# A change to a kernel

A Trainium2 kernel in Tile for eight cores. Each change is traced through the code before it is run; then its result is given, and at the end why.

## The inputs

From the reference program:

~~~python
kernel_name = 'mk_adaln_d1_jaxref_r8_658952'
_drawn_inputs = setup_float32
def setup_float32(seed: int=0):
    np.random.seed(seed)
    _w = jnp.asarray
    def _L0_attn_setup():
        import jax, jax.numpy as jnp
        import numpy as np
        D = 128
        key = jax.random.key(0)
        k0, k1, k2, k3 = jax.random.split(key, 4)
        x = jax.random.normal(k0, (4, 256, D), dtype=jnp.float32)
        Wk = jax.random.normal(k1, (D, D), dtype=jnp.float32) * 0.02
        Wq = jax.random.normal(k2, (D, D), dtype=jnp.float32) * 0.02
        Wv = jax.random.normal(k3, (D, D), dtype=jnp.float32) * 0.02
        return {'x': x, 'Wk': Wk, 'Wq': Wq, 'Wv': Wv}
    _L0_attn_in = _L0_attn_setup()
    def _L0_ffn_setup():
        import jax, jax.numpy as jnp
        import numpy as np
        B, S, H, E, K = (2, 128, 128, 8, 2)
        F = 4 * H
        key = jax.random.key(0)
        ks = jax.random.split(key, 8)
        std = 0.02
        return {'x': jax.random.normal(ks[0], (B, S, H), jnp.float32), 'gate_w': jax.random.normal(ks[1], (E, H), jnp.float32) * (std / np.sqrt(H)), 'gate_bias': jnp.zeros((E,), jnp.float32), 'Wu': jax.random.normal(ks[2], (E, F, H), jnp.float32) * std, 'bu': jnp.zeros((E, F), jnp.float32), 'Wd': jax.random.normal(ks[3], (E, H, F), jnp.float32) * std, 'bd': jnp.zeros((E, H), jnp.float32), 'sWu': jax.random.normal(ks[4], (F, H), jnp.float32) * std, 'sbu': jnp.zeros((F,), jnp.float32), 'sWd': jax.random.normal(ks[5], (H, F), jnp.float32) * std, 'sbd': jnp.zeros((H,), jnp.float32)}
    _L0_ffn_in = _L0_ffn_setup()
    _L0_c = _w((lambda *s: np.random.randn(*s).astype(np.float32) * 0.05)(2, 128))
    _L0_wmod = _w((lambda *s: np.random.randn(*s).astype(np.float32) * 0.05)(128, 6 * 128) * 128 ** (-0.5))
    _d = {'L0_attn_x': _L0_attn_in['x'], 'L0_attn_Wk': _L0_attn_in['Wk'], 'L0_attn_Wq': _L0_attn_in['Wq'], 'L0_attn_Wv': _L0_attn_in['Wv'], 'L0_ffn_gate_w': _L0_ffn_in['gate_w'], 'L0_ffn_gate_bias': _L0_ffn_in['gate_bias'], 'L0_ffn_Wu': _L0_ffn_in['Wu'], 'L0_ffn_bu': _L0_ffn_in['bu'], 'L0_ffn_Wd': _L0_ffn_in['Wd'], 'L0_ffn_bd': _L0_ffn_in['bd'], 'L0_ffn_sWu': _L0_ffn_in['sWu'], 'L0_ffn_sbu': _L0_ffn_in['sbu'], 'L0_ffn_sWd': _L0_ffn_in['sWd'], 'L0_ffn_sbd': _L0_ffn_in['sbd'], 'L0_c': _L0_c, 'L0_wmod': _L0_wmod}
    _x0 = _d['L0_attn_x']
    _d['L0_attn_x'] = jax.random.normal(jax.random.fold_in(jax.random.key(0), 1), (2, 2048, 128), dtype=_x0.dtype)
    del _x0
    return _d
def setup_float32(seed=0):
    import zlib
    import numpy as np
    out = dict(_drawn_inputs(seed))
    spreads = {'L0_ffn_gate_bias': (0.0, 0.352),
     'L0_ffn_bu': (0.0, 0.8),
     'L0_ffn_bd': (0.0, 0.467),
     'L0_ffn_sbu': (0.0, 0.8),
     'L0_ffn_sbd': (0.0, 2.0)}
    factors = {'L0_attn_Wk': 8.0,
     'L0_attn_Wq': 8.0,
     'L0_attn_Wv': 8.0,
     'L0_ffn_gate_w': 5.202,
     'L0_ffn_Wu': 6.016,
     'L0_ffn_Wd': 5.437,
     'L0_ffn_sWu': 8.0,
     'L0_ffn_sWd': 8.0,
     'L0_c': 2.695,
     'L0_wmod': 2.765}
    for name, (base, spread) in spreads.items():
        noise = np.random.default_rng([zlib.crc32(name.encode()), seed]).standard_normal(out[name].shape)
        drawn = base * np.exp(spread * noise) if base else spread * noise
        out[name] = jnp.asarray(drawn.astype(out[name].dtype))
    for name, factor in factors.items():
        out[name] = (out[name] * factor).astype(out[name].dtype)
    return out
def setup_inputs():
    return {k: jnp.asarray(v).astype(jnp.bfloat16) for k, v in setup_float32(0).items()}
~~~

## The kernel

This version passes the check below.

~~~python
import numpy as np
import ml_dtypes
import concourse.bass as bass
from concourse import mybir
from concourse.libnrt import PhysicalAddress, get_dma_mask_from_physical, logical_to_physical_core_id
from contextlib import ExitStack
BF = mybir.dt.bfloat16
F32 = mybir.dt.float32
I32 = mybir.dt.int32
ALU = mybir.AluOpType
ACTF = mybir.ActivationFunctionType
AX = mybir.AxisListType
NEG = -1e30
def input_shard_spec():
    eight = ("core_a", "core_b", "hbm")
    return {
        "L0_attn_x": ("core_a", None, None),
        "L0_c": ("core_a", None),
        "L0_ffn_Wu": (eight, None, None),
        "L0_ffn_Wd": (eight, None, None),
    }
def _mask_table():
    def tok(i):
        return 256 * (i // 2) + 2 * np.arange(128) + (i % 2)
    t = np.zeros((4, 2, 128, 4, 128), np.float32)
    for j in range(4):
        q = tok(j)
        for i in range(4):
            bad = tok(i)[:, None] > q[None, :]
            t[j, 0, :, i, :] = np.where(bad, NEG, 0.0)
            t[j, 1, :, i, :] = np.where(bad.T, NEG, 0.0)
    return t.reshape(4, 2, 128, 512).astype(ml_dtypes.bfloat16)
def kernel(tc, ins, outs):
    nc = tc.nc
    x = ins["L0_attn_x"][0]
    out = outs[0]
    G8 = [list(range(8))]
    masks = nc.inline_tensor(_mask_table(), name="mask_table")
    with ExitStack() as es:
        cp = es.enter_context(tc.tile_pool(name="cp", bufs=1))
        wp = es.enter_context(tc.tile_pool(name="wp", bufs=3))
        psA = es.enter_context(tc.psum_pool(name="psA", bufs=3))
        psB = es.enter_context(tc.psum_pool(name="psB", bufs=3))
        psO = es.enter_context(tc.psum_pool(name="psO", bufs=2))
        ET = mybir.EngineType
        ALL = {ET.PE, ET.Activation, ET.DVE, ET.Pool, ET.SP}
        manual = ExitStack()
        manual.enter_context(tc.manual_schedule(engines=ALL))
        ident = cp.tile([128, 128], BF, name="ident")
        nc.gpsimd.memset(ident[:], 0.0)
        nc.gpsimd.affine_select(
            out=ident[:], in_=ident[:], compare_op=ALU.not_equal, fill=1.0, base=0,
            pattern=[[-1, 128]], channel_multiplier=1,
        )
        epsT = cp.tile([128, 1], F32, name="epsT")
        nc.gpsimd.memset(epsT[:], 1e-5)
        identP = cp.tile([128, 128], BF, name="identP")
        nc.gpsimd.tensor_scalar(identP[:], ident[:], -1.0 / 128.0, None, ALU.add)
        cT = cp.tile([128, 1], BF, name="cT")
        xg = [cp.tile([128, 4, 128], BF, name=f"xg{g}") for g in range(4)]
        wmod = cp.tile([128, 768], BF, name="wmod")
        wqkv = cp.tile([128, 3, 128], BF, name="wqkv")
        def load_x(eng, g):
            eng.dma_start(
                out=xg[g][:].rearrange("p (b u) d -> p b u d", u=2),
                in_=x[512 * g : 512 * (g + 1), :].rearrange("(b p u) d -> p b u d", p=128, u=2),
            )
        nc.scalar.preload_act_table_set("natural_log_exp_and_others")
        nc.scalar.dma_start(out=cT[:], in_=ins["L0_c"].rearrange("o d -> d o"))
        nc.scalar.dma_start(out=wmod[:, 0:256], in_=ins["L0_wmod"][:, 0:256])
        nc.scalar.dma_start(out=wqkv[:, 0], in_=ins["L0_attn_Wq"][:, :])
        pid = nc.sync.partition_id()
        jp = pid % 4
        xqb = cp.tile([128, 4, 128], BF, name="xqb")
        nc.sync.dma_start(
            out=xqb[:],
            in_=x[:, :].rearrange("(s b p u) d -> b u p s d", s=4, b=2, u=2)[bass.ds(jp // 2, 1), bass.ds(jp % 2, 1)].rearrange(
                "b u p s d -> (b u p) s d"
            ),
        )
        nc.sync.dma_start(out=wqkv[:, 1], in_=ins["L0_attn_Wk"][:, :])
        load_x(nc.sync, 0)
        nc.sync.dma_start(out=wmod[:, 256:768], in_=ins["L0_wmod"][:, 256:768])
        load_x(nc.sync, 1)
        mk = cp.tile([128, 512], BF, name="mk")
        nc.sync.dma_start(out=mk[:], in_=masks[bass.ds(jp, 1), 0, :, :].rearrange("o p f -> (o p) f"))
        load_x(nc.sync, 2)
        load_x(nc.sync, 3)
        swun = cp.tile([128, 4, 128], BF, name="swun")
        nc.sync.dma_start(out=swun[:], in_=ins["L0_ffn_sWu"][:, :].rearrange("(n p) d -> p n d", p=128))
        swdn = cp.tile([128, 512], BF, name="swdn")
        nc.sync.dma_start(out=swdn[:], in_=ins["L0_ffn_sWd"][:, :])
        mk7 = cp.tile([128, 7, 512], BF, name="mk7")
        nc.sync.dma_start(out=mk7[:, 3], in_=masks[bass.ds(jp, 1), 1, :, :].rearrange("o p f -> (o p) f"))
        nc.gpsimd.dma_start(out=wqkv[:, 2], in_=ins["L0_attn_Wv"][:, :])
        wun = cp.tile([128, 4, 128], BF, name="wun")
        nc.gpsimd.dma_start(out=wun[:], in_=ins["L0_ffn_Wu"][0].rearrange("(n p) d -> p n d", p=128))
        wdn = cp.tile([128, 512], BF, name="wdn")
        nc.gpsimd.dma_start(out=wdn[:], in_=ins["L0_ffn_Wd"][0])
        misc = cp.tile([44, 128], BF, name="misc")
        nc.gpsimd.dma_start(out=misc[0:32, :], in_=ins["L0_ffn_bu"][:, :].rearrange("e (n p) -> (e n) p", p=128))
        nc.gpsimd.dma_start(out=misc[32:36, :], in_=ins["L0_ffn_sbu"][:].rearrange("(n p) -> n p", p=128))
        nc.gpsimd.dma_start(out=misc[36:44, :], in_=ins["L0_ffn_gate_w"][:, :])
        bd9 = cp.tile([9, 128], BF, name="bd9")
        nc.gpsimd.dma_start(out=bd9[0:8, :], in_=ins["L0_ffn_bd"][:, :])
        nc.gpsimd.dma_start(out=bd9[8:9, :], in_=ins["L0_ffn_sbd"][:].unsqueeze(0))
        gbias = cp.tile([128, 8], BF, name="gbias")
        nc.gpsimd.dma_start(out=gbias[:], in_=ins["L0_ffn_gate_bias"][:].unsqueeze(0).to_broadcast([128, 8]))
        ident32 = cp.tile([128, 128], F32, name="ident32")
        nc.gpsimd.tensor_copy(ident32[:], ident[:])
        wt = cp.tile([128, 4, 9], F32, name="wt")
        nc.gpsimd.memset(wt[:, :, 8:9], 0.1)
        def stats(src, pairs, name):
            t = cp.tile([128, pairs, 6], F32, name=f"st_{name}")
            for b in range(pairs):
                nc.vector.bn_stats(t[:, b], src(b).rearrange("p u d -> p d u"))
            return t
        def rstd(t, pairs, name):
            r = cp.tile([128, pairs, 2], F32, name=f"rs_{name}")
            nc.scalar.activation(r[:], t[:, :, 2::3], ACTF.Ln, scale=1.0 / 128.0, bias=epsT[:])
            nc.scalar.activation(r[:], r[:], ACTF.Exp, scale=-0.5)
            return r
        def normalise(eng, dst, src, st, rs, i):
            b, u = divmod(i, 2)
            eng.tensor_scalar(dst, src, st[:, b, 1 + 3 * u : 2 + 3 * u], rs[:, b, u : u + 1], ALU.subtract, ALU.mult)
        wz = cp.tile([128, 512], BF, name="wz")
        nc.vector.memset(wz[:], 0.0)
        pwarm = [psA.tile([128, 512], F32, name="pwarm", tag="a")]
        def warm(n, w=128):
            for _ in range(n):
                nc.tensor.matmul(pwarm[0][:, 0:w], lhsT=wz[:, 0:128], rhs=wz[:, 0:w], start=True, stop=True)
        xT = [cp.tile([128, 512], BF, name=f"xT{g}") for g in range(4)]
        V = [cp.tile([128, 4, 129], BF, name=f"V{g}") for g in range(4)]
        for g in range(4):
            nc.vector.memset(V[g][:, :, 128:129], 1.0)
        st = [None] * 4
        rs = [None] * 4
        def kstats(g):
            st[g] = stats(lambda b: xg[g][:, 2 * b : 2 * b + 2, :], 2, f"k{g}")
        def tr4(src):
            pz = psB.tile([128, 512], BF, name="pz", tag="b")
            for i in range(4):
                nc.tensor.transpose(pz[:, i * 128 : (i + 1) * 128], src[:, i], ident[:])
            return pz
        def trw(up, dn, pool=psB, tag="b"):
            pt = pool.tile([128, 1024], BF, name="pt", tag=tag)
            for n in range(4):
                nc.tensor.transpose(pt[:, n * 128 : (n + 1) * 128], up[:, n, :], ident[:])
            for n in range(4):
                nc.tensor.transpose(pt[:, 512 + n * 128 : 512 + (n + 1) * 128], dn[:, n * 128 : (n + 1) * 128], ident[:])
            return pt
        ee = cp.tile([128, 3], F32, name="ee")
        warm(7, 512)
        nc.scalar.activation(ee[:, 0:1], cT[:], ACTF.Exp, scale=-1.0)
        nc.vector.tensor_scalar(ee[:, 1:2], ee[:, 0:1], 1.0, None, ALU.add)
        nc.vector.reciprocal(ee[:, 2:3], ee[:, 1:2])
        sc = cp.tile([128, 1], BF, name="sc")
        nc.vector.tensor_tensor(sc[:], ee[:, 2:3], cT[:], ALU.mult)
        sc2 = cp.tile([128, 128], BF, name="sc2")
        nc.vector.tensor_scalar(sc2[:], sc[:].to_broadcast([128, 128]), 2.0, None, ALU.mult)
        pc = psB.tile([128, 8], F32, name="pc", tag="b")
        for n, idx in enumerate((1, 0)):
            nc.tensor.matmul(pc[:, n : n + 1], lhsT=wmod[:, idx * 128 : (idx + 1) * 128], rhs=sc[:], start=True, stop=True)
        mods = cp.tile([128, 4], F32, name="mods")
        nc.vector.tensor_scalar(mods[:, 0:1], pc[:, 0:1], 1.0, None, ALU.add)
        nc.vector.tensor_copy(mods[:, 1:2], pc[:, 1:2])
        stq = stats(lambda b: xqb[:, 2 * b : 2 * b + 2, :], 2, "q")
        warm(3, 512)
        TP = cp.tile([128, 128], BF, name="TP")
        nc.vector.tensor_scalar(TP[:], identP[:], mods[:, 0:1], None, ALU.mult)
        sab = cp.tile([128, 128], BF, name="sab")
        nc.vector.tensor_copy(sab[:], mods[:, 1:2].to_broadcast([128, 128]))
        rsq = rstd(stq, 2, "q")
        pw = psB.tile([128, 512], F32, name="pw", tag="b")
        nc.tensor.matmul(pw[:, 0:128], lhsT=wqkv[:, 0], rhs=TP[:], start=True, stop=True)
        nc.tensor.matmul(pw[:, 128:256], lhsT=wqkv[:, 1], rhs=TP[:], start=True, stop=True)
        nc.tensor.matmul(pw[:, 256:257], lhsT=wqkv[:, 0], rhs=sab[:, 0:1], start=True, stop=True)
        AA = cp.tile([128, 257], BF, name="AA")
        nc.scalar.copy(AA[:], pw[:, 0:257])
        gab = cp.tile([128, 256], F32, name="gab")
        gsg = cp.tile([128, 256], F32, name="gsg")
        ga2 = cp.tile([128, 256], F32, name="ga2")
        pzx0 = psA.tile([128, 512], BF, name="pzx0", tag="a")
        for i in range(4):
            nc.tensor.transpose(pzx0[:, i * 128 : (i + 1) * 128], xg[0][:, i], ident[:])
        pM = psB.tile([128, 132], F32, name="pM", tag="b")
        nc.tensor.matmul(pM[:, 0:128], lhsT=AA[:, 0:128], rhs=AA[:, 128:256], start=True, stop=True)
        nc.tensor.matmul(pM[:, 128:129], lhsT=AA[:, 128:256], rhs=AA[:, 256:257], start=True, stop=True)
        M = cp.tile([128, 128], BF, name="M")
        m0 = cp.tile([128, 1], F32, name="m0")
        zq = cp.tile([128, 4, 128], BF, name="zq")
        for i in range(4):
            r = rsq[:, i // 2, i % 2 : i % 2 + 1]
            nc.vector.tensor_scalar(zq[:, i], xqb[:, i], r, None, ALU.mult)
        nc.scalar.copy(xT[0][:], pzx0[:])
        nc.scalar.mul(M[:], pM[:, 0:128], 1.0 / np.sqrt(128.0))
        nc.scalar.mul(m0[:], pM[:, 128:129], 1.0 / np.sqrt(128.0))
        pzq = []
        for h in range(2):
            pz = psB.tile([128, 256], BF, name="pzq", tag="b")
            for k in range(2):
                nc.tensor.transpose(pz[:, k * 128 : (k + 1) * 128], zq[:, 2 * h + k], ident[:])
            pzq.append(pz)
        ptm = trw(wun, wdn, psO, "o")
        mine = cp.tile([128, 1024], BF, name="mine")
        zqT = cp.tile([128, 512], BF, name="zqT")
        nc.vector.tensor_copy(zqT[:, 0:256], pzq[0][:])
        nc.scalar.copy(zqT[:, 256:512], pzq[1][:])
        kstats(0)
        G = cp.tile([128, 512], BF, name="G")
        pG = [psA.tile([128, 256], F32, name="pG0", tag="a"), psB.tile([128, 256], F32, name="pG1", tag="b")]
        for h in range(2):
            nc.tensor.matmul(pG[h][:], lhsT=M[:], rhs=zqT[:, 256 * h : 256 * (h + 1)], start=True, stop=True)
        nc.vector.tensor_scalar(G[:, 0:256], pG[0][:], m0[:], None, ALU.add)
        nc.scalar.activation(G[:, 256:512], pG[1][:], ACTF.Identity, bias=m0[:])
        pg = psO.tile([128, 264], F32, name="pg", tag="o")
        nc.tensor.matmul(pg[:, 0:128], lhsT=sc2[:], rhs=wmod[:, 256:384], start=True, stop=True)
        nc.tensor.matmul(pg[:, 128:256], lhsT=sc2[:], rhs=wmod[:, 640:768], start=True, stop=True)
        for n, idx in ((256, 3), (257, 4)):
            nc.tensor.matmul(pg[:, n : n + 1], lhsT=wmod[:, idx * 128 : (idx + 1) * 128], rhs=sc[:], start=True, stop=True)
        pwv = psB.tile([128, 256], F32, name="pwv", tag="b")
        nc.tensor.matmul(pwv[:, 0:128], lhsT=TP[:], rhs=wqkv[:, 2], start=True, stop=True)
        nc.tensor.matmul(pwv[:, 128:256], lhsT=sab[:], rhs=wqkv[:, 2], start=True, stop=True)
        warm(1, 512)
        pgs = cp.tile([128, 256], F32, name="pgs")
        nc.vector.tensor_copy(pgs[:], pg[:, 0:256])
        rs[0] = rstd(st[0], 2, "k0")
        mT = cp.tile([128, 44], F32, name="mT")
        nc.vector.scalar_tensor_tensor(ga2[:, 0:128], pgs[:, 0:128], -1.0, pgs[:, 0:128], ALU.mult, ALU.max)
        nc.vector.tensor_scalar(gsg[:, 0:128], pgs[:, 0:128], 0.0, 0.5, ALU.is_ge, ALU.subtract)
        kstats(1)
        nc.vector.scalar_tensor_tensor(gab[:, 0:128], ga2[:, 0:128], 0.5, gsg[:, 0:128], ALU.max, ALU.mult)
        nc.vector.tensor_scalar(mods[:, 3:4], pg[:, 257:258], 1.0, None, ALU.add)
        nc.vector.tensor_copy(mods[:, 2:3], pg[:, 256:257])
        gbB = cp.tile([128, 128], BF, name="gbB")
        WV = cp.tile([128, 128], BF, name="WV")
        nc.vector.tensor_tensor(WV[:], pwv[:, 0:128], gab[:, 0:128], ALU.mult)
        cst = cp.tile([128, 128], F32, name="cst")
        nc.vector.tensor_tensor(cst[:], pwv[:, 128:256], gab[:, 0:128], ALU.mult)
        every = cp.tile([128, 8, 1024], BF, name="every")
        xqc = cp.tile([128, 4, 128], F32, name="xqc")
        def values(g):
            pv_ = psB.tile([128, 4, 128], F32, name="pv_", tag="b")
            for i in range(4):
                nc.tensor.matmul(pv_[:, i], lhsT=xT[g][:, i * 128 : (i + 1) * 128], rhs=WV[:], start=True, stop=True)
            return pv_
        def values_out(g, pv_):
            nc.vector.tensor_tensor(
                V[g][:, :, 0:128], pv_[:], rs[g][:].rearrange("p b u -> p (b u)").unsqueeze(2).to_broadcast([128, 4, 128]), ALU.mult
            )
        poA = psO.tile([128, 3, 129], F32, name="poA", tag="o")
        poB = psO.tile([128, 1, 129], F32, name="poB", tag="o")
        def scores(ps, g, i, W):
            blk = slice(i * 128, (i + 1) * 128)
            if g in (0, 3):
                nc.tensor.matmul(ps[:, 0:128], lhsT=ident[:], rhs=mk[:, blk], start=True, stop=False)
                nc.tensor.matmul(ps[:, 0:128], lhsT=xT[g][:, blk], rhs=G[:, g * 128 : (g + 1) * 128], start=False, stop=True)
                if g == 0:
                    nc.tensor.matmul(ps[:, 128:W], lhsT=xT[g][:, blk], rhs=G[:, 128:512], start=True, stop=True)
            else:
                nc.tensor.matmul(ps[:, 0:W], lhsT=xT[g][:, blk], rhs=G[:, g * 128 : 512], start=True, stop=True)
        def pv(g, i, pT):
            for s in list(range(g + 1, 4)) + [g]:
                po, c = (poA if s < 3 else poB), s % 3
                first = (g, i) == (0, 0) and s in (1, 3)
                last = (g, i, s) in ((2, 3, 2), (3, 3, 3))
                nc.tensor.matmul(
                    po[:, c], lhsT=pT[:, (s - g) * 128 : (s - g + 1) * 128], rhs=V[g][:, i], start=first, stop=last,
                )
        h2T = cp.tile([128, 512], BF, name="h2T")
        h2T32 = cp.tile([128, 512], F32, name="h2T32")
        x2 = cp.tile([128, 4, 128], F32, name="x2")
        lg = cp.tile([128, 4, 8], F32, name="lg")
        rl = cp.tile([128, 4], F32, name="rl")
        bad = cp.tile([128, 4], BF, name="bad")
        good = cp.tile([128, 4], F32, name="good")
        nbad = cp.tile([1, 1], I32, name="nbad")
        onesc = cp.tile([128, 1], BF, name="onesc")
        nc.vector.memset(onesc[:], 1.0)
        def check(po, h):
            sl = slice(3 * h, 3 + h)
            nc.vector.tensor_scalar(good[:, sl], po[:, :, 128], 1e-30, None, ALU.is_ge)
            yield
            nc.vector.scalar_tensor_tensor(good[:, sl], po[:, :, 128], 1e30, good[:, sl], ALU.is_le, ALU.mult)
            yield
        def after(po, h):
            sl = slice(3 * h, 3 + h)
            nc.vector.reciprocal(rl[:, sl], po[:, :, 128])
            yield
            for s in range(3 * h, 3 + h):
                nc.vector.scalar_tensor_tensor(x2[:, s], po[:, s % 3, 0:128], rl[:, s : s + 1], xqc[:, s], ALU.mult, ALU.add)
            sl = slice(2 * h, 2 * h + 2)
            yield
            st2 = stats(lambda b: x2[:, sl, :], 1, f"x2{h}")
            yield
            rs2 = rstd(st2, 1, f"x2{h}")
            if h == 1:
                nc.scalar.preload_act_table_set("gelu_and_others")
            yield
            z2 = cp.tile([128, 2, 128], F32, name=f"zz{h}")
            for k in range(2):
                normalise(nc.vector, z2[:, k], x2[:, 2 * h + k], st2, rs2, k)
                yield
            for k in range(2):
                c = 256 * h + 128 * k
                nc.tensor.transpose(pzz[0][:, c : c + 128], z2[:, k], ident32[:])
            yield
        def h2_bf16():
            nc.scalar.activation(h2T[:], pzz[0][:], ACTF.Identity, scale=mods[:, 3:4], bias=mods[:, 2:3])
        def h2_f32(h):
            c = slice(256 * h, 256 * h + 256)
            nc.vector.tensor_scalar(h2T32[:, c], pzz[0][:, c], mods[:, 3:4], mods[:, 2:3], ALU.mult, ALU.add)
        def gate(h):
            sl = slice(2 * h, 2 * h + 2)
            pl = psB.tile([128, 2, 8], F32, name="pl", tag="b")
            for k in range(2):
                s = 2 * h + k
                nc.tensor.matmul(pl[:, k], lhsT=h2T32[:, 128 * s : 128 * (s + 1)], rhs=mT[:, 36:44], start=True, stop=True)
            nc.vector.tensor_tensor(lg[:, sl], pl[:], gbias[:].unsqueeze(1).to_broadcast([128, 2, 8]), ALU.add)
            for k in range(2):
                nc.vector.max(m8[:, 2 * h + k], lg[:, 2 * h + k])
        m8 = cp.tile([128, 4, 8], F32, name="m8")
        dum = cp.tile([128, 1], F32, name="dum")
        shw = cp.tile([128, 1024], BF, name="shw")
        mk01 = cp.tile([128, 512], BF, name="mk01")
        nc.vector.tensor_scalar(mk01[:], mk[:], -1.0, None, ALU.is_ge)
        full = [cp.tile([128, 8, 128], BF, name=f"full{s}") for s in range(4)]
        units = [(g, i) for g in range(4) for i in range(4)]
        pss = {}
        pts = {}
        def unit_scores(n):
            g, i = units[n]
            pss[n] = psA.tile([128, 512], F32, name="ps", tag="a")
            scores(pss[n], g, i, 128 * (4 - g))
        def unit_exp(n):
            g, i = units[n]
            W = 128 * (4 - g)
            pts[n] = wp.tile([128, 512], BF, name="pT", tag="pT", bufs=8)
            nc.scalar.activation(pts[n][:, 0:W], pss[n][:, 0:W], ACTF.Exp, scale=rs[g][:, i // 2, i % 2 : i % 2 + 1])
            if g in (1, 2):
                (nc.gpsimd if n < 10 else nc.vector).tensor_tensor(pts[n][:, 0:128], pts[n][:, 0:128], mk01[:, i * 128 : (i + 1) * 128], ALU.mult)
        def unit_pv(n):
            pv(*units[n], pts[n])
        def unit(n, *pvs):
            if n < 16:
                unit_scores(n)
                unit_exp(n)
            for m in pvs:
                unit_pv(m)
        def scale_wd(W):
            Wv = W.rearrange("p (n h) -> p n h", h=128)
            nc.gpsimd.tensor_tensor(Wv, Wv, gbB[:].unsqueeze(1).to_broadcast([128, 4, 128]), ALU.mult)
        A = after(poA, 0)
        B = after(poB, 1)
        unit(0)
        pz1 = tr4(xg[1])
        unit(1)
        nc.scalar.copy(mine[:, 0:512], ptm[:, 0:512])
        nc.vector.tensor_copy(xT[1][:], pz1[:])
        unit(2)
        nc.scalar.copy(mine[:, 512:1024], ptm[:, 512:1024])
        gather = ExitStack()
        cc = gather.enter_context(tc.collective(replica_groups=G8, shared_outs=[every[:]], sems=1))
        inc = cc.remote_dma_broadcast_einops(every[:], mine[:], remote_sem=cc.sems[0], repeat="R p f -> S p R f")
        for s in range(4):
            nc.gpsimd.tensor_tensor(xqc[:, s], xqb[:, s], cst[:], ALU.add)
        unit(3)
        rs[1] = rstd(st[1], 2, "k1")
        pv0 = values(0)
        values_out(0, pv0)
        pv1 = values(1)
        unit(4)
        kstats(2)
        values_out(1, pv1)
        pz2_ = tr4(xg[2])
        rs[2] = rstd(st[2], 2, "k2")
        unit(16, 0)
        unit(5, 1, 2)
        nc.vector.tensor_copy(xT[2][:], pz2_[:])
        kstats(3)
        unit(6, 3)
        pv2 = values(2)
        values_out(2, pv2)
        rs[3] = rstd(st[3], 2, "k3")
        unit(7, 4)
        pz3 = tr4(xg[3])
        nc.vector.tensor_copy(xT[3][:], pz3[:])
        unit(8, 5)
        unit(9, 6)
        pm = psB.tile([128, 48], BF, name="pm", tag="b")
        nc.tensor.transpose(pm[:, 0:44], misc[0:44, :], ident[0:44, 0:44])
        nc.vector.tensor_copy(mT[:], pm[:, 0:44])
        pv3 = values(3)
        values_out(3, pv3)
        unit(10, 7)
        unit(11, 8)
        unit(12, 9)
        unit(13, 10, 11)
        CA = check(poA, 0)
        CB = check(poB, 1)
        next(A)
        next(CA)
        next(A)
        next(A)
        unit(14, 12)
        unit(15)
        pts_ = trw(swun, swdn)
        unit(16, 13, 14, 15)
        nc.scalar.copy(shw[:, 0:512], pts_[:, 0:512])
        nc.scalar.mul(shw[:, 512:1024], pts_[:, 512:1024], 0.1)
        next(A)
        next(B)
        next(CB)
        next(B)
        next(CA)
        next(B)
        next(CB)
        next(A)
        next(A)
        nc.vector.tensor_scalar(bad[:], good[:], -1.0, 1.0, ALU.mult, ALU.add)
        pwarm[0] = psA.tile([128, 512], F32, name="pwarm", tag="a")
        warm(8, 512)
        pzz = [psB.tile([128, 512], F32, name="pzz", tag="b")]
        next(A)
        next(B)
        next(B)
        next(B)
        pn = psB.tile([1, 4], F32, name="pn", tag="b")
        nc.tensor.matmul(pn[:], lhsT=onesc[:], rhs=bad[:], start=True, stop=True)
        nc.vector.tensor_reduce(nbad[:], pn[:], AX.X, ALU.max)
        next(B)
        h2_bf16()
        nc.gpsimd.tensor_scalar(gsg[:, 128:256], pgs[:, 128:256], 0.0, 0.5, ALU.is_ge, ALU.subtract)
        nc.gpsimd.tensor_tensor(ga2[:, 128:256], pgs[:, 128:256], gsg[:, 128:256], ALU.mult)
        nc.gpsimd.tensor_scalar(ga2[:, 128:256], ga2[:, 128:256], 0.25, 2.0, ALU.max, ALU.mult)
        nc.gpsimd.tensor_tensor(gbB[:], ga2[:, 128:256], gsg[:, 128:256], ALU.mult)
        nc.gpsimd.tensor_tensor(bd9[:], bd9[:], gbB[0:9, :], ALU.mult)
        scale_wd(shw[:, 512:1024])
        cc.wait_inc(cc.sems[0], inc, acquire=[every[:]])
        gather.close()
        for e in range(8):
            scale_wd(every[:, e, 512:1024])
        for f in full:
            nc.gpsimd.memset(f[:], 0.0)
        manual.close()
        def slow():
            zfT = []
            for g in range(4):
                zf = wp.tile([128, 4, 128], BF, name="zf", tag="zf")
                for i in range(4):
                    normalise(nc.vector, zf[:, i], xg[g][:, i], st[g], rs[g], i)
                pz = tr4(zf)
                t = cp.tile([128, 512], BF, name=f"zfT{g}")
                nc.vector.tensor_copy(t[:], pz[:])
                zfT.append(t)
            nc.gpsimd.memset(mk7[:, 0:3], 0.0)
            nc.gpsimd.memset(mk7[:, 4:7], NEG)
            mk7f = mk7[:].rearrange("p n k -> p (n k)")
            x2f = x2[:].rearrange("p s d -> p (s d)")
            xqf = xqc[:].rearrange("p s d -> p (s d)")
            with tc.For_i(0, 4) as s:
                mx = wp.tile([128, 4], F32, name="mx", tag="mx")
                pss = []
                for g in range(4):
                    ps = (psA if g < 3 else psB).tile([128, 512], F32, name="ps", tag="a" if g < 3 else "b")
                    nc.tensor.matmul(ps[:], lhsT=G[:, bass.ds(s * 128, 128)], rhs=zfT[g][:], start=True, stop=True)
                    sm_ = wp.tile([128, 512], F32, name="sm_", tag="sm_", bufs=4)
                    nc.vector.tensor_tensor(sm_[:], ps[:], mk7f[:, bass.ds((g + 3) * 512 - s * 512, 512)], ALU.add)
                    nc.vector.reduce_max(mx[:, g : g + 1], sm_[:], AX.X)
                    pss.append(sm_)
                negm = wp.tile([128, 1], F32, name="negm", tag="negm")
                nc.vector.tensor_reduce(negm[:], mx[:], AX.X, ALU.max, negate=True)
                po = psO.tile([128, 129], F32, name="po", tag="o")
                for g in range(4):
                    p = wp.tile([128, 512], BF, name="pT", tag="pT", bufs=8)
                    nc.scalar.activation(p[:], pss[g][:], ACTF.Exp, bias=negm[:])
                    pt = psB.tile([128, 512], BF, name="ptt", tag="b")
                    for i in range(4):
                        nc.tensor.transpose(pt[:, i * 128 : (i + 1) * 128], p[:, i * 128 : (i + 1) * 128], ident[:])
                    pT = wp.tile([128, 512], BF, name="pT", tag="pT", bufs=8)
                    nc.vector.tensor_copy(pT[:], pt[:])
                    for i in range(4):
                        nc.tensor.matmul(po[:], lhsT=pT[:, i * 128 : (i + 1) * 128], rhs=V[g][:, i], start=(g == 0 and i == 0), stop=(g == 3 and i == 3))
                r = wp.tile([128, 1], F32, name="r1", tag="r1")
                nc.vector.reciprocal(r[:], po[:, 128:129])
                nc.vector.scalar_tensor_tensor(
                    x2f[:, bass.ds(s * 128, 128)], po[:, 0:128], r[:], xqf[:, bass.ds(s * 128, 128)], ALU.mult, ALU.add
                )
                xs = x2f[:, bass.ds(s * 128, 128)]
                st2 = wp.tile([128, 1, 6], F32, name="sst", tag="sst")
                nc.vector.bn_stats(st2[:, 0], xs.unsqueeze(1).to_broadcast([128, 2, 128]).rearrange("p u d -> p d u"))
                rs2 = rstd(st2, 1, "slow")
                z2 = wp.tile([128, 128], F32, name="sz2", tag="sz2")
                normalise(nc.vector, z2[:], xs, st2, rs2, 0)
                nc.tensor.transpose(pzz[0][:, bass.ds(s * 128, 128)], z2[:], ident32[:])
            h2_bf16()
            nc.scalar.activation(dum[:], h2T[:, 511:512], ACTF.Gelu)
        nb = nc.values_load(nbad[0:1, 0:1], min_val=0, max_val=512, skip_runtime_bounds_check_because="a count of at most 512 queries")
        with tc.If(nb > 0):
            slow()
        manual = ExitStack()
        manual.enter_context(tc.manual_schedule(engines=ALL))
        acc = cp.tile([128, 4, 128], F32, name="acc")
        th = cp.tile([128, 4, 8], F32, name="th")
        sel = cp.tile([128, 4, 8], F32, name="sel")
        sm = cp.tile([128, 4], F32, name="sm")
        wb = cp.tile([128, 4, 9], BF, name="wb")
        wT = cp.tile([9, 512], BF, name="wT")
        def weights():
            nc.vector.tensor_tensor(sel[:], lg[:], m8[:, :, 1:2].to_broadcast([128, 4, 8]), ALU.is_ge)
            nc.vector.scalar_tensor_tensor(th[:], th[:], 1.0, sel[:], ALU.add, ALU.mult)
            nc.vector.tensor_reduce(sm[:], th[:], AX.X, ALU.add)
            nc.vector.tensor_scalar(sm[:], sm[:], 2e-6, None, ALU.add)
            nc.vector.reciprocal(sm[:], sm[:])
            nc.vector.tensor_tensor(wt[:, :, 0:8], th[:], sm[:].unsqueeze(2).to_broadcast([128, 4, 8]), ALU.mult)
            nc.vector.tensor_copy(wb[:], wt[:])
        def W_of(e):
            return shw if e == 8 else every[:, e, :]
        class Piece:
            def __init__(self, e, s0, s1):
                self.e, self.s0, self.s1 = e, s0, s1
            def up(self, k):
                if k == 0:
                    self.a1 = wp.tile([128, 4, 512], BF, name="a1", tag="a1")
                c = slice(128 * self.s0, 128 * self.s1)
                n = 128 * (self.s1 - self.s0)
                pu = psA.tile([128, 512], F32, name="pu", tag="a")
                nc.tensor.matmul(pu[:, 0:n], lhsT=W_of(self.e)[:, k * 128 : (k + 1) * 128], rhs=h2T[:, c], start=True, stop=True)
                nc.scalar.activation(self.a1[:, k, c], pu[:, 0:n], ACTF.Gelu, bias=mT[:, 4 * self.e + k : 4 * self.e + k + 1])
            def down(self, k):
                if k == 0:
                    self.py = psO.tile([128, 4, 128], F32, name="py", tag="o")
                W = W_of(self.e)[:, 512 + k * 128 : 512 + (k + 1) * 128]
                for s in range(self.s0, self.s1):
                    nc.tensor.matmul(
                        self.py[:, s], lhsT=self.a1[:, k, s * 128 : (s + 1) * 128], rhs=W,
                        start=(k == 0 and s == self.s0), stop=(k == 3 and s == self.s1 - 1),
                    )
        def accumulate(p, base, dst=None):
            for s in range(p.s0, p.s1):
                d = acc[:, s] if dst is None else dst(s)
                nc.vector.scalar_tensor_tensor(d, p.py[:, s], wt[:, s, p.e : p.e + 1], base[:, s], ALU.mult, ALU.add)
        def run(pieces, hooks, lag=3):
            q = [(p, k) for p in pieces for k in range(4)]
            for i in range(len(q) + lag):
                if i < len(q):
                    q[i][0].up(q[i][1])
                if i in (2, 4):
                    gate(i // 2 - 1)
                if i >= lag:
                    p, k = q[i - lag]
                    p.down(k)
                    for f in hooks.get((p, k), ()):
                        f()
        full8 = {e: Piece(e, 0, 4) for e in (8, 0, 1, 2, 3, 4, 5, 6)}
        tail = {(e, h): Piece(e, 2 * h, 2 * h + 2) for e in (7,) for h in range(2)}
        res = [cp.tile([128, 128], BF, name=f"res{s}") for s in range(4)]
        def soft():
            nc.scalar.activation(th[:], lg[:], ACTF.Tanh, scale=0.5)
            weights()
        pwt, pbd = [], []
        def wtrans(k):
            if k == 0:
                pwt.append(psB.tile([9, 512], BF, name="pwt", tag="b"))
            nc.tensor.transpose(pwt[0][:, k * 128 : (k + 1) * 128], wb[:, k], ident[:])
            if k == 3:
                nc.vector.tensor_copy(wT[:], pwt[0][:])
        def down_biases(k):
            if k == 0:
                pbd.append(psB.tile([128, 4, 128], F32, name="pbd", tag="b"))
            nc.tensor.matmul(pbd[0][:, k], lhsT=wT[:, k * 128 : (k + 1) * 128], rhs=bd9[:], start=True, stop=True)
            if k == 3:
                nc.vector.tensor_tensor(acc[:], acc[:], pbd[0][:], ALU.add)
        hooks = {(full8[8], 1): [soft]}
        hooks[(full8[8], 3)] = [lambda: nc.vector.tensor_tensor(acc[:], full8[8].py[:], x2[:], ALU.add)]
        hooks[(full8[0], 3)] = [lambda: accumulate(full8[0], acc)]
        hooks[(full8[1], 3)] = [lambda: accumulate(full8[1], acc)]
        for e in range(2, 7):
            hooks[(full8[e], 3)] = [lambda e=e: accumulate(full8[e], acc)]
        for h in range(2):
            hooks[(tail[7, h], 3)] = [
                lambda h=h: accumulate(tail[7, h], acc, lambda s: res[s][:])
            ]
        for k in range(4):
            hooks.setdefault((full8[1], 2), []).append(lambda k=k: wtrans(k))
            hooks.setdefault((full8[3], 2), []).append(lambda k=k: down_biases(k))
        h2_f32(0)
        h2_f32(1)
        run(
            [full8[e] for e in (8, 0, 1, 2, 3, 4, 5, 6)] + [tail[7, 0], tail[7, 1]], hooks
        )
        manual.close()
        with tc.collective(replica_groups=G8, shared_outs=[f[:] for f in full], sems=4) as cc:
            for arm in tc.SwitchCoreId([ET.Pool], n=512):
                rank = arm.logical % 8
                base = arm.logical - rank
                phys = [logical_to_physical_core_id(base + r, arm.node_id_4) for r in range(8)]
                root = PhysicalAddress.from_phys(phys[0], node_id=arm.node_id_4)
                for i in range(4):
                    cc.remote_dma(
                        full[i][:, rank], res[i][:], remote_sem=cc.sems[i], pid=root.pnc, routing_id=root.rid,
                        dma_engine_mask=get_dma_mask_from_physical(phys[rank], phys[0]),
                    )
                if rank == 0:
                    inc = sum(bin(get_dma_mask_from_physical(p, phys[0])).count("1") for p in phys)
                    for i in range(4):
                        cc.wait_inc(cc.sems[i], inc, acquire=[full[i][:]])
        for s in range(4):
            for b in range(2):
                eng = nc.sync if b == 0 else nc.scalar
                eng.dma_start(
                    out=out[b, 512 * s : 512 * (s + 1), :].rearrange("(k p u) d -> p k u d", p=128, u=2),
                    in_=full[s][:, b * 4 : (b + 1) * 4, :].rearrange("p (k u) d -> p k u d", u=2),
                )
~~~

## The check

Each version is built for the chip and then run in the instruction-level simulator with its race detector on. The run must end, and the outputs must be finite and agree with the reference within bounds. A version can fail by a data race, a semaphore race, a deadlock, NaN or inf, wrong values, a read of memory that it has not written, or a refusal by the build. The simulator fills memory that was never written with NaN and refuses most reads of bytes that still belong to an earlier tile. Tile gives a tile its slot at its first write; tiles of one tag take their slots in the order in which the code first writes them, while other ready work may be reordered; a deadlock over slots is found when the kernel is built.

## Change 1, to the kernel above

~~~diff
--- before.py
+++ after.py
@@ -302,14 +302,14 @@
                 normalise(nc.vector, z2[:, k], x2[:, 2 * h + k], st2, rs2, k)
                 yield
             for k in range(2):
-                c = 256 * h + 128 * k
-                nc.tensor.transpose(pzz[0][:, c : c + 128], z2[:, k], ident32[:])
+                nc.tensor.transpose(pzz[h][:, 128 * k : 128 * (k + 1)], z2[:, k], ident32[:])
             yield
         def h2_bf16():
-            nc.scalar.activation(h2T[:], pzz[0][:], ACTF.Identity, scale=mods[:, 3:4], bias=mods[:, 2:3])
+            nc.vector.tensor_scalar(h2T[:, 0:256], pzz[0][:], mods[:, 3:4], mods[:, 2:3], ALU.mult, ALU.add)
+            nc.scalar.activation(h2T[:, 256:512], pzz[1][:], ACTF.Identity, scale=mods[:, 3:4], bias=mods[:, 2:3])
         def h2_f32(h):
             c = slice(256 * h, 256 * h + 256)
-            nc.vector.tensor_scalar(h2T32[:, c], pzz[0][:, c], mods[:, 3:4], mods[:, 2:3], ALU.mult, ALU.add)
+            nc.vector.tensor_scalar(h2T32[:, c], pzz[h][:], mods[:, 3:4], mods[:, 2:3], ALU.mult, ALU.add)
         def gate(h):
             sl = slice(2 * h, 2 * h + 2)
             pl = psB.tile([128, 2, 8], F32, name="pl", tag="b")
@@ -320,8 +320,8 @@
             for k in range(2):
                 nc.vector.max(m8[:, 2 * h + k], lg[:, 2 * h + k])
         m8 = cp.tile([128, 4, 8], F32, name="m8")
+        shw = cp.tile([128, 1024], BF, name="shw")
         dum = cp.tile([128, 1], F32, name="dum")
-        shw = cp.tile([128, 1024], BF, name="shw")
         mk01 = cp.tile([128, 512], BF, name="mk01")
         nc.vector.tensor_scalar(mk01[:], mk[:], -1.0, None, ALU.is_ge)
         full = [cp.tile([128, 8, 128], BF, name=f"full{s}") for s in range(4)]
@@ -416,20 +416,19 @@
         next(B)
         next(CB)
         next(A)
+        nc.vector.tensor_scalar(bad[:], good[:], -1.0, 1.0, ALU.mult, ALU.add)
         next(A)
-        nc.vector.tensor_scalar(bad[:], good[:], -1.0, 1.0, ALU.mult, ALU.add)
         pwarm[0] = psA.tile([128, 512], F32, name="pwarm", tag="a")
         warm(8, 512)
-        pzz = [psB.tile([128, 512], F32, name="pzz", tag="b")]
+        pn = psB.tile([1, 4], F32, name="pn", tag="b")
+        nc.tensor.matmul(pn[:], lhsT=onesc[:], rhs=bad[:], start=True, stop=True)
+        pzz = [psB.tile([128, 256], F32, name=f"pzz{h}", tag="b") for h in range(2)]
         next(A)
+        next(B)
+        nc.vector.tensor_reduce(nbad[:], pn[:], AX.X, ALU.max)
         next(B)
         next(B)
         next(B)
-        pn = psB.tile([1, 4], F32, name="pn", tag="b")
-        nc.tensor.matmul(pn[:], lhsT=onesc[:], rhs=bad[:], start=True, stop=True)
-        nc.vector.tensor_reduce(nbad[:], pn[:], AX.X, ALU.max)
-        next(B)
-        h2_bf16()
         nc.gpsimd.tensor_scalar(gsg[:, 128:256], pgs[:, 128:256], 0.0, 0.5, ALU.is_ge, ALU.subtract)
         nc.gpsimd.tensor_tensor(ga2[:, 128:256], pgs[:, 128:256], gsg[:, 128:256], ALU.mult)
         nc.gpsimd.tensor_scalar(ga2[:, 128:256], ga2[:, 128:256], 0.25, 2.0, ALU.max, ALU.mult)
@@ -458,11 +457,12 @@
             mk7f = mk7[:].rearrange("p n k -> p (n k)")
             x2f = x2[:].rearrange("p s d -> p (s d)")
             xqf = xqc[:].rearrange("p s d -> p (s d)")
+            z2f = cp.tile([128, 512], F32, name="z2f")
             with tc.For_i(0, 4) as s:
                 mx = wp.tile([128, 4], F32, name="mx", tag="mx")
                 pss = []
                 for g in range(4):
-                    ps = (psA if g < 3 else psB).tile([128, 512], F32, name="ps", tag="a" if g < 3 else "b")
+                    ps = psA.tile([128, 512], F32, name="ps", tag="a")
                     nc.tensor.matmul(ps[:], lhsT=G[:, bass.ds(s * 128, 128)], rhs=zfT[g][:], start=True, stop=True)
                     sm_ = wp.tile([128, 512], F32, name="sm_", tag="sm_", bufs=4)
                     nc.vector.tensor_tensor(sm_[:], ps[:], mk7f[:, bass.ds((g + 3) * 512 - s * 512, 512)], ALU.add)
@@ -490,11 +490,10 @@
                 st2 = wp.tile([128, 1, 6], F32, name="sst", tag="sst")
                 nc.vector.bn_stats(st2[:, 0], xs.unsqueeze(1).to_broadcast([128, 2, 128]).rearrange("p u d -> p d u"))
                 rs2 = rstd(st2, 1, "slow")
-                z2 = wp.tile([128, 128], F32, name="sz2", tag="sz2")
-                normalise(nc.vector, z2[:], xs, st2, rs2, 0)
-                nc.tensor.transpose(pzz[0][:, bass.ds(s * 128, 128)], z2[:], ident32[:])
-            h2_bf16()
-            nc.scalar.activation(dum[:], h2T[:, 511:512], ACTF.Gelu)
+                normalise(nc.vector, z2f[:, bass.ds(s * 128, 128)], xs, st2, rs2, 0)
+            for s in range(4):
+                nc.tensor.transpose(pzz[s // 2][:, 128 * (s % 2) : 128 * (s % 2 + 1)], z2f[:, 128 * s : 128 * (s + 1)], ident32[:])
+            nc.scalar.activation(dum[:], pzz[1][:, 255:256], ACTF.Gelu)
         nb = nc.values_load(nbad[0:1, 0:1], min_val=0, max_val=512, skip_runtime_bounds_check_because="a count of at most 512 queries")
         with tc.If(nb > 0):
             slow()
@@ -584,6 +583,7 @@
         for k in range(4):
             hooks.setdefault((full8[1], 2), []).append(lambda k=k: wtrans(k))
             hooks.setdefault((full8[3], 2), []).append(lambda k=k: down_biases(k))
+        h2_bf16()
         h2_f32(0)
         h2_f32(1)
         run(
~~~

### Trace

1. Hunks, in order.
   - `after`: the transposes go to `pzz[h]`, columns `128*k`, instead of one 512-column tile.
   - `h2_bf16`: split into a DVE half from `pzz[0]` and an ACT half from `pzz[1]`. `h2_f32(h)` reads `pzz[h]`.
   - `shw` and `dum` swap allocation lines.
   - Main line: `bad` moves ahead of one `next(A)`; `pn` and its matmul move ahead of `pzz`; `pzz` becomes two [128, 256] F32 tiles of psB tag "b"; the `nbad` reduce moves between B steps; the early `h2_bf16()` goes.
   - `slow`: new `z2f`; `ps` always from psA tag "a"; `normalise` writes `z2f`; four static transposes follow the loop; `dum` reads `pzz[1]`.
   - `h2_bf16()` is now called after the If, before `h2_f32(0)`.

2. Are the generators still driven to their ends? `after` has seven stages: reciprocal, x2, stats, rstd, norm 0, norm 1, transposes.
   - A: three calls before `unit(14, 12)`, then one, then `next(A)`, `bad`, `next(A)`, and one after `pzz`: seven.
   - B: three before, and after `pzz` one, the reduce, then three more: seven.
   - The last B call issues the transposes into `pzz[1]`. Nothing is dropped.

3. Is `good` complete when `bad` reads it? CA covers columns 0:3, CB column 3. CA's second stage runs at the second `next(CA)`, CB's second at the second `next(CB)`. Both stand above the `next(A)` that precedes `bad`. All four columns are written and multiplied, so the early `bad` sees final data.

4. Is the name `pzz` bound when a generator reads it? The seventh A call, the first to touch `pzz[h]`, follows the line `pzz = [psB.tile([128, 256], F32, name=f"pzz{h}", tag="b") for h in range(2)]`. The list has two entries and h is 0 or 1. For k = 0 and 1 the columns are 0:128 and 128:256, so every element of both tiles is written before a read.

5. Slots of psB, three of them. First writes in code order: `pm`, `pv_` of `values(3)`, `pts_`, `pn`, `pzz0`, `pzz1`.
   - `pm` is freed by the `mT` copy, `pv_` by `values_out(3, pv3)`, `pts_` by the two ACT instructions that fill `shw`.
   - All those readers precede the `pn` matmul in the code and stand before the new waits on their own queues.
   - Together `pn`, `pzz0` and `pzz1` need at most the three slots. `pn` is freed by the `nbad` reduce.

6. Is there a cycle among the queues? PE: warm, `pn`, A transposes, B transposes. DVE: `bad`, A norm 1, reduce, B norm 0, B norm 1. ACT: the `shw` fills, A rstd, B rstd, the table preload.
   - `pn` needs `bad`, which is earlier on DVE than the reduce.
   - A's transposes need A norm 1, also earlier than the reduce.
   - B norm 0 needs B rstd from ACT, which needs B stats, issued before `bad`.
   - B's transposes need B norm 1 and the slot freed by the ACT fills. No edge points back.

7. psB while `pzz0` and `pzz1` stay live over the If. One slot is left for `slow`.
   - Prologue: `pz` from `tr4`, four times, each emptied by the copy to `t`.
   - Loop: the old code took one `ps` and four `ptt` from psB per trip; now only `ptt`. For g = 0, `ptt` takes the slot, four transposes fill it, `nc.vector.tensor_copy(pT[:], pt[:])` frees it; g = 1, 2 and 3 repeat that.
   - None of the copies waits on a later psB tile. One slot suffices, with less overlap.

8. psA in `slow`: four `ps` per trip in three slots. The g = 3 tile needs the g = 0 tile freed, which the add into `sm_` does. `sm_` has `bufs=4`, so the four masked score tiles can live together until the exp. `pwarm[0]` was last touched by `warm(8, 512)` and holds nothing.

9. `z2f`: trip s = 0 writes columns 0:128, s = 2 writes 256:384, s = 3 writes 384:512. After the loop, the static s = 0..3 transposes read those columns into `pzz[0]` 0:128, `pzz[0]` 128:256, `pzz[1]` 0:128 and `pzz[1]` 128:256. This matches the fast layout. `x2f` is already written by DVE at a run-time offset, so the access form is not new. Rebinding `s` after the loop has no later user inside `slow`. SBUF grows by 2048 bytes less the three 512-byte `sz2` slots; that is small.

10. Does the activation table still hold gelu at the join? The fast path runs the preload in B's fourth stage. `slow` uses Ln and Exp, and its last ACT instruction is `dum`'s Gelu on `pzz[1][:, 255:256]`, a column written by the s = 3 transpose. `Identity` in the moved `h2_bf16` is a cheap function, which the Trainium skill's ScalarE page places in every set under its filler.

11. Does any reader of `h2T` lose its writer? In the old code `slow` read `h2T` for `dum`; that read is gone. The first remaining reader is the `up` matmul in `run`, and `h2_bf16()` now stands just above `h2_f32(0)`, before `run`. On either branch it reads the final `pzz`, so values agree with the old pair of calls. Columns 0:256 come from DVE and 256:512 from ACT, disjoint. The DVE form has PSUM F32 in, bf16 SBUF out and two F32 pointer scalars, the form `h2_f32` already had.

12. Can ACT and DVE collide in a bank? DVE reads `pzz[0]`, then `pzz[0]` again, then `pzz[1]` in `h2_f32(1)`, while ACT reads `pzz[1]` in `h2_bf16`. The Trainium skill's PSUM page counts read against read in one bank and quadrant as a collision. Both reads are of one tile, and Tile's bank tracker serializes any same-bank pair of two engines within a tensor; `manual_schedule` is used throughout with semaphores still generated. ACT's read of `pzz[1]` and the DVE read of `pzz[0]` lie in two banks, since live PSUM tiles are padded to one each.

13. `gate(0)` at i = 2 takes a `pl` from psB: `pn`'s slot is free. `gate(1)` takes another, freed by `h2_f32`. `pwt` and `pbd` come later still. Those readers of `pzz` stand above `run` on DVE and ACT, so no wait points forward.

14. Swapping `shw` and `dum` changes only allocation order. Both are separate cp tiles written before use.

15. Weighing: no step leaves a fault open. The riskiest new access is the pair of reads of `pzz[1]` by ACT and DVE, now close in time. It is closed by same-tile bank tracking on `h2T[:, 256:512], pzz[1][:]` against `h2T32[:, c], pzz[h][:]`. Second is the single psB slot left to `slow`, closed by the `tensor_copy` after each group of four transposes. The forecast is that the version passes.

Verdict before the run: it passes the check (chance of passing: 90 in 100).

### Result

The version deadlocked.

~~~text
concourse.bass_interp.DeadlockException: Deadlock detected!
Tile ptt_691 (needed by I-653, BassTileLoopBlock from kernel.py::461) is waiting for a slot of tag 'b' of pool 'psB' (bufs=3); only 2 of that tag's slots are held (by pzz0_560, pzz1_561), but this control-flow block can't start until as many are free as its body uses.
If the tiles on a line above must be live at the same time, raise bufs= for their tag or give some of them another tag.
Core 0, ins I-750, InstMatmult from kernel.py::495 deadlocked waiting for instruction I-749, InstTensorScalarPtr from kernel.py::125 to complete in instruction I-750
Core 0, ins I-751, InstMatmult from kernel.py::495 deadlocked waiting for instruction I-749, InstTensorScalarPtr from kernel.py::125 to complete in instruction I-751
Core 0, ins I-751, InstMatmult from kernel.py::495 deadlocked waiting for instruction I-750, InstMatmult from kernel.py::495 to start in instruction I-751
Core 0, ins I-753, InstMatmult from kernel.py::495 deadlocked waiting for instruction I-752, InstMatmult from kernel.py::495 to start in instruction I-753
Core 0, ins I-754, InstActivation from kernel.py::496 deadlocked waiting for instruction I-753, InstMatmult from kernel.py::495 to complete in instruction I-754
Core 0, ins I-754, InstActivation from kernel.py::496 deadlocked waiting for instruction I-752, InstMatmult from kernel.py::495 to complete in instruction I-754
Core 0, ins I-3525, BassTileRelease from test.py::541 deadlocked waiting for instruction I-754, InstActivation from kernel.py::496 to complete in instruction I-3525
Core 0, ins I-3589, BassTileRelease from test.py::541 deadlocked waiting fo
~~~

## Trying a fix

The message names `ptt_691` of psB tag "b" (bufs=3), needed by the loop block of `slow`. `pzz0_560` and `pzz1_561` hold two slots, which leaves one, and the block may start only when as many are free as its body uses. Step 7 counted that one slot but took reuse between `ptt` tiles as enough. The change's `pzz = [psB.tile([128, 256], ...) for h in range(2)]` takes the two held slots, and its transposes now stand after the loop, whose body uses neither tile: both tiles stay live until `h2_bf16` and `h2_f32` after the If, so no wait can free them. The message gives no body count, and its end is cut. The repair must take the slow branch off psB. psA has three slots, all free after `warm(8, 512)`, and keeps both `pzz` tiles. psO has only two, one for `po`. The `pz` tiles of `tr4(zf)` rely on the same single slot and move too.

~~~diff
--- before.py
+++ after.py
@@ -138,6 +138,6 @@
         def kstats(g):
             st[g] = stats(lambda b: xg[g][:, 2 * b : 2 * b + 2, :], 2, f"k{g}")
-        def tr4(src):
-            pz = psB.tile([128, 512], BF, name="pz", tag="b")
+        def tr4(src, pool=psB, tag="b"):
+            pz = pool.tile([128, 512], BF, name="pz", tag=tag)
             for i in range(4):
                 nc.tensor.transpose(pz[:, i * 128 : (i + 1) * 128], src[:, i], ident[:])
@@ -449,5 +449,5 @@
                 for i in range(4):
                     normalise(nc.vector, zf[:, i], xg[g][:, i], st[g], rs[g], i)
-                pz = tr4(zf)
+                pz = tr4(zf, psA, "a")
                 t = cp.tile([128, 512], BF, name=f"zfT{g}")
                 nc.vector.tensor_copy(t[:], pz[:])
@@ -475,5 +475,5 @@
                     p = wp.tile([128, 512], BF, name="pT", tag="pT", bufs=8)
                     nc.scalar.activation(p[:], pss[g][:], ACTF.Exp, bias=negm[:])
-                    pt = psB.tile([128, 512], BF, name="ptt", tag="b")
+                    pt = psA.tile([128, 512], BF, name="ptt", tag="a")
                     for i in range(4):
                         nc.tensor.transpose(pt[:, i * 128 : (i + 1) * 128], p[:, i * 128 : (i + 1) * 128], ident[:])
~~~

With the patch `slow` takes no psB tile, so the two live `pzz` tiles cannot hold its loop back. psA enters the If with three free slots. Per trip it serves four `ps` and then four `ptt`, each freed by a DVE read that waits on no later psA tile; the four `pz` end before the loop. All fit one bank. The remaining risk is a fault hidden behind the deadlock, such as `z2f`, first written inside the loop and read after it. Chance of passing: 85 in 100.

The patched version passed the check.

The pass confirms that the slow branch no longer asks psB for slots it cannot get, in the check only, not on a chip. The patch cures the fault and keeps both `pzz` tiles; in exchange `ptt` and `pz` share psA's three slots with `ps`. "The repair must take the slow branch off psB" is too strong: the message names only `ptt`, in the loop block. No run tested the `tr4` move alone.

## Why change 1 failed

The deciding rule is printed in the message: a control-flow block starts only when enough slots of the tag are free for its body. Releases inside the body come too late to help it start. Before the change the loop's body itself wrote the single 512-column `pzz`, which left two slots, and that version passed even with one `ps` of psB in the body. How the builder counts the body's use is not printed; the two results put the failing body's need above one.

On a chip. The build stops while the instructions are being ordered, so no program exists and nothing reaches a chip.

The trace in hindsight. Step 7 went wrong. It counted correctly that "One slot is left for `slow`", then ran the four `ptt` tiles one after another and closed with "One slot suffices, with less overlap". That assumes a loop body takes slots one at a time, as straight-line code does. The printed code shows a `tc.For_i` whose body makes four separate `ptt` tiles, with both `pzz` tiles live on either side, which should have raised the question of what the block needs before it starts.

Step 12 is also false where it says "`manual_schedule` is used throughout". `manual.close()` stands before `def slow()`, and the second `manual` opens only after the If, so `slow` is ordered by Tile's scheduler.

Step 15 ranked the single slot second and closed it with the same `tensor_copy` argument. Step 11 is false in one clause that does no harm: `h2_f32` writes the F32 tile `h2T32`, so the DVE form with a bf16 output was not the form it already had. The patched version showed no second fault.

To carry over. When a change keeps one more tile of a tag live across a loop or If block, compare the free slots with what the block's body needs before it starts; the `tensor_copy` releases inside this body did not bring its need down to one slot.
